# A change to a kernel

A Trainium2 kernel in raw Bass. Each change is traced through the code before it is run; then its result is given, and at the end why.

## The inputs

From the reference program:

~~~python
kernel_name = 'mk_xattn_ffn_d1_seqx_r4_0ca18f'
~~~

The reference program's inputs, by name, type and shape:

~~~text
x: float32 [16, 128, 1024]
ctx_4096: float32 [16, 128, 1024]
L0_xattn_Wq: float32 [512, 128]
L0_xattn_Wk: float32 [512, 128]
L0_xattn_Wv: float32 [512, 128]
L0_xattn_Wo: float32 [128, 512]
L0_xattn_bo: float32 [128]
L0_xattn_g: float32 [1, 128, 1]
L0_ffn_Wq: float32 [64, 1024]
L0_ffn_Wr: float32 [48, 64]
L0_ffn_aux_keys: float32 [256, 64]
L0_ffn_aux_values: float32 [256, 1024]
L0_ffn_Wvd: float32 [64, 1024]
L0_ffn_Wvu: float32 [1024, 64]
L0_ffn_Wu1: float32 [256, 1024]
L0_ffn_bu1: float32 [256]
L0_ffn_Wu2: float32 [1, 256]
L0_ffn_bu2: float32 [1]
L0_ffn_gate_w1: float32 []
L0_ffn_gate_bias: float32 []
L0_ffn_log_rel: float32 [256]
~~~

## The kernel

This version passes the check below. Parts that the changes do not touch are left out, as marked.

~~~python
import concourse.bass as bass
from concourse import mybir
from contextlib import ExitStack
F32 = mybir.dt.float32
F32R = mybir.dt.float32r
ALU = mybir.AluOpType
ACT = mybir.ActivationFunctionType
AX = mybir.AxisListType.X
P = 128
B = 16
C = 128
N = 1024
H, DH = 8, 64
HD = H * DH
T = HD // P
J = N // P
HALF = N // 2
PAIR = 2 * H
EARLY = 8
YB = 4
BY_VECTOR = 4
BLK = 32
QUAD = P // BLK
MOVED = 16 * QUAD * QUAD
LN_EPS = 1e-5
NORM_FLOOR = 1e-24
BOT, RDIM, NSLOT, TOPK, VB = 64, 48, 256, 8, 64
UH = N // 4
UQ = UH + BOT
NEG = -3.0e38
TAU_LOW, TAU_HIGH, EARLY_EXIT = 0.5, 2.0, 0.05
def wait(engine, sem, value):
    if value > 0:
        engine.wait_ge(sem, value)
def place(h):
    return (h % 2) * (H // 2) + h // 2
def attention_ffn_kernel(nc, x, ctx_rows, ctx_cols, WqT_raw, WkT_raw, Wv_rows, WoT_rows, bo_row, g_col, Wuq_cols,
# ... lines 38 to 40 left out
    with ctx:
        def sb(name, shape, dt=F32, scope=ctx):
            return scope.enter_context(nc.sbuf_tensor(name, shape, dt))
        def sem(name):
            return ctx.enter_context(nc.semaphore(name))
        X = sb("x_all", [P, B, N])
# ... lines 47 to 50 left out
        rstd2 = sb("rstd2", [P, B, 1])
        nb2 = sb("nb2", [P, B, 1])
        VV = sb("VV", [P, NSLOT // P, P])
        scoreB = sb("scoreB", [P, 2 * NSLOT])
        q_hd = sb("q_hd", [P, T, N])
        qs_sb = sb("qs_sb", [P, 2, N])
        mt_sb = sb("mt_sb", [P, 2, T, C])
# ... lines 58 to 92 left out
        U = sb("U", [P, H, C], scope=att)
# ... lines 94 to 105 left out
        ffn = ExitStack()
        Wuq_in = sb("Wuq_in", [P, J, UQ], scope=ffn)
        WuqT = [sb(f"WuqT{s}", [P, J, UQ], F32R, ffn) for s in ("_hi", "_lo")]
        q_rows = sb("q_rows", [P, B, P], scope=ffn)
        hbuf = sb("hbuf", [P, 2, N], scope=ffn)
        bu1 = sb("bu1", [P, UH], scope=ffn)
        hT = [sb(f"hT{s}", [P, 2, J, C], F32R, ffn) for s in ("_hi", "_lo")]
        Wu2 = sb("Wu2", [P, UH], scope=ffn)
        units = sb("units", [P, 2, UH], scope=ffn)
        query = sb("query", [P, B, C], scope=ffn)
        WvuT_in = sb("WvuT_in", [P, N], scope=ffn)
        WvuT_hi = sb("WvuT_hi", [P, N], F32R, ffn)
        WvuT_lo = sb("WvuT_lo", [P, N], F32R, ffn)
# ... lines 119 to 128 left out
        learned = sb("learned", [P, B, 1], scope=ffn)
        top8 = sb("top8", [P, 2, TOPK], scope=ffn)
        replaced = sb("replaced", [P, NSLOT], scope=ffn)
        outside = sb("outside", [P, NSLOT], scope=ffn)
        logits = sb("logits", [P, 2, NSLOT], scope=ffn)
        nlmax = sb("nlmax", [P, 2], scope=ffn)
        w_sb = sb("w_sb", [P, 2, NSLOT], scope=ffn)
# ... lines 136 to 144 left out
        y_out = q_hd
        def ps(name, shape):
            return ctx.enter_context(nc.psum_tensor(name, shape, F32))
# ... lines 148 to 153 left out
        def k_psum(b, i):
            return q_slot if b == 0 and i % 2 else k_slot
        def unit_psum(b):
            return gm if b < EARLY else turn[:, b % 2 * HALF:(b % 2 + 1) * HALF]
        def early_step(b, i):
            return 4 * (b - B - 1) + i
        small = [gm[:, :], ob[:, :]]
        w_psum = turn[:, 0:NSLOT]
        z_psum = turn[:, HALF:HALF + C]
        def score_psum(b):
            return k_slot[:, b * HALF:(b + 1) * HALF] if b < 2 else small[b % 2]
        def query_psum(b):
            return q_slot[:, b % 2 * HALF:b % 2 * HALF + P] if b >= B - 2 else small[b % 2][:, 0:P]
        def queries(b):
            if b == B:
                return range(B - 2, B)
            return range(2 * (b - EARLY - 1), 2 * (b - EARLY))
        def last_parts(b):
            return [slice(0, HALF), slice(HALF, N)] if b == B - 1 else [slice(0, N)]
        logtotal_psum = gm[:, HALF - 1:HALF]
        k_weights_in = sem("k_weights_in")
# ... lines 175 to 179 left out
        log_rel_in = sem("log_rel_in")
# ... lines 181 to 186 left out
        out_stored = [sem(f"out_stored{k}") for k in range(YB)]
# ... lines 188 to 198 left out
        score_ready = sem("score_ready")
# ... lines 200 to 255 left out
        y_done = sem("y_done")
        h_T = sem("h_T")
        hT_hi_done = sem("hT_hi_done")
        hT_lo_done = sem("hT_lo_done")
        units_prod = sem("units_prod")
        units_biased = sem("units_biased")
        rows_copied = sem("rows_copied")
        rows_T = sem("rows_T")
        query_done = sem("query_done")
        gelu_done = sem("gelu_done")
        gelu_weighted = sem("gelu_weighted")
        learned_done = sem("learned_done")
        gate_tanh = sem("gate_tanh")
# ... lines 269 to 271 left out
        scores = sem("scores")
        top_step = sem("top_step")
        masked = sem("masked")
        outside_done = sem("outside_done")
        logits_ready = sem("logits_ready")
        w_done = sem("w_done")
        w_T = sem("w_T")
# ... lines 279 to 285 left out
        f_scaled = sem("f_scaled")
        wrec_done = sem("wrec_done")
        oscale_done = sem("oscale_done")
        y_ready = sem("y_ready")
        y_last = sem("y_last")
        block = ctx.enter_context(nc.Block())
        PERIODS = B + 3
        TABLES, FFN_DMAS = 5, 5
        def has(b):
            return 0 <= b < B
        @block.sync
        def _(sp):
            def load_ctx(b):
                wait(sp, ctx_hi_done, b)
                wait(sp, ctx_lo_done, b)
                sp.dma_start(ctx_in[:, :], ctx_rows[b]).then_inc(ctx_loaded, 16)
            def load_ctxT(b):
                wait(sp, g_prod, 2 * (b - 1))
                sp.dma_start(ctxT[:, b % 2, :, :], ctx_cols[b]).then_inc(ctxT_in[b % 2], 16)
            def load_x(b):
                sp.dma_start(X[:, b, :], x[b]).then_inc(x_in[b % 2], 16)
            def move_k(b, half):
                sp.wait_ge(k_T, 4 * b + 2 * half + 2)
                wait(sp, g_prod, 2 * (b - 1) + half + 1)
                for q in range(QUAD):
                    for a in range(QUAD):
                        sp.dma_start(ekT[q * BLK:(q + 1) * BLK, 2 * half:2 * half + 2, a, :],
                                     kt[a * BLK:(a + 1) * BLK, 2 * half:2 * half + 2,
                                        q * J * BLK:(q + 1) * J * BLK]).then_inc(k_moved[half], 16)
# ... lines 315 to 336 left out
            for half in range(2):
                sp.wait_ge(k_moved[half], MOVED * B)
            sp.dma_start(Wuq_in[:, :, :], Wuq_cols).then_inc(wuq_in, 16)
            sp.dma_start(bu1[:, :], bu1_row.broadcast_to([P, UH])).then_inc(ffn_in, 16)
            sp.wait_ge(q_prod, 4 * B)
            sp.wait_ge(g_prod, 2 * B)
            sp.wait_ge(m_prod, B)
            for src, dst in ((Wu2_row.broadcast_to([P, UH]), Wu2[:, :]),
                             (bu2_row.broadcast_to([P, 1]), bu2[:, :]),
                             (gate_w_row.broadcast_to([P, 1]), gate_w[:, :]),
                             (gate_b_row.broadcast_to([P, 1]), gate_b[:, :])):
                sp.dma_start(dst, src).then_inc(ffn_in, 16)
            sp.dma_start(WvuT_in[:, :], WvuT_raw).then_inc(wvu_in, 16)
            for b in range(B - BY_VECTOR):
                sp.wait_ge(y_ready, b + 1)
                sp.dma_start(out[b], y_out[:, b % YB, :]).then_inc(out_stored[b % YB], 16)
            parts = 0
            for b in range(B - BY_VECTOR, B):
                for cols in last_parts(b):
                    parts += 1
                    sp.wait_ge(y_last, parts)
                    sp.dma_start(out[b][:, cols], y_out[:, b % YB, cols]).then_inc(out_stored[b % YB], 16)
            for k in range(YB):
                sp.wait_ge(out_stored[k], 16 * (B // YB + (k == YB - 1)))
        @block.tensor
        def _(pe):
            def product(dst, lhs, rhs):
                nc.tensor.matmul(dst, lhs[0], rhs[0], start=True, stop=False)
                nc.tensor.matmul(dst, lhs[1], rhs[0], start=False, stop=False)
                return nc.tensor.matmul(dst, lhs[0], rhs[1], start=False, stop=True)
            def k_tile(b, i):
                pe.wait_ge(ctx_lo_done, b + 1)
                wait(pe, k_exp, 4 * b + i - (b == 0))
                for n in range(2):
                    cols = slice(n * HALF, (n + 1) * HALF)
                    last = product(k_psum(b, i)[:, cols], [w[:, i * P:(i + 1) * P] for w in WkT],
                                   [ctx_hi[:, b % 2, cols], ctx_lo[:, b % 2, cols]])
                last.then_inc(k_prod, 1)
# ... lines 375 to 402 left out
            def m_product(b):
                pe.wait_ge(g_copied, b + 1)
                for h in range(H):
                    r = DH * (h % 2)
                    last = nc.tensor.matmul(gm[r:r + DH, (h // 2) * C:(h // 2 + 1) * C],
                                            g_sb[:, h * DH:(h + 1) * DH], U[:, place(h), :], start=True, stop=True)
                last.then_inc(m_prod, 1)
# ... lines 410 to 423 left out
            def o_turn(b):
                pe.wait_ge(o_scaled, b + 1)
                for j in range(J):
                    last = nc.tensor.transpose(turn[:, j * P:(j + 1) * P], o_sb[:, b % 2, j, :], ident[:, :])
                last.then_inc(o_T, 1)
            def head_products():
                pe.wait_ge(head_weights_in, 16 * 2)
                for h in range(H):
                    r = DH * (h % 2)
                    last = nc.tensor.matmul(turn[:, place(h) * C:(place(h) + 1) * C], Wv_in[r:r + DH, h // 2, :],
                                            WoT_in[r:r + DH, h // 2, :], start=True, stop=True)
                last.then_inc(u_prod, 1)
# ... lines 436 to 443 left out
            def score_product():
                pe.wait_ge(vv_copied, 1)
                pe.wait_ge(rk_copied, 1)
                nc.tensor.matmul(ob[0:BOT, 0:NSLOT], Wr_in, rkT, start=True, stop=True).then_inc(b1_prod, 1)
# ... lines 448 to 455 left out
            def hidden_products(b, k):
                pe.wait_ge(hT_hi_done, b + 1)
                pe.wait_ge(hT_lo_done, b + 1)
                before = b if b < EARLY else b - 1
                wait(pe, units_biased, before)
                wait(pe, rows_copied, before)
                dst = unit_psum(b)
                for j in range(J):
                    for n, (a, c) in enumerate(((0, 0), (1, 0), (0, 1))):
                        last = nc.tensor.matmul(dst[:, 0:UQ], hT[a][:, k, j, :], WuqT[c][:, j, :],
                                                start=(j == 0 and n == 0), stop=(j == J - 1 and n == 2))
                last.then_inc(units_prod, 1)
            def query_transpose(b, k):
                pe.wait_ge(rows_copied, max(b, EARLY - 1) + 1)
                wait(pe, query_done, b - 1)
                nc.tensor.transpose(query_psum(b), q_rows[:, b, :], ident[:, :]).then_inc(rows_T, 1)
            def score(b):
                pe.wait_ge(query_done, b + 1)
                if b >= 4:
                    pe.wait_ge(masked, b - 1)
                nc.tensor.matmul(score_psum(b), query[:, b, :], scoreB[:, :], start=True, stop=True).then_inc(scores, 1)
            def hidden_step(b):
                if b == EARLY + 5:
                    pe.wait_ge(logsum_done, 1)
                    pe.wait_ge(query_done, 2 * (b - EARLY - 1))
                    nc.tensor.matmul(logtotal_psum, ones[:, :], logsum[:, :], start=True, stop=True).then_inc(logtotal, 1)
                if b + 1 < B:
                    if b == 0:
                        pe.wait_ge(q_sub, 4 * B)
                    h_transpose(b + 1, (b + 1) % 2)
                if b < B:
                    if b == 0:
                        pe.wait_ge(mt_copied, B)
                        pe.wait_ge(wuq_hi, 1)
                        pe.wait_ge(wuq_lo, 1)
                    if b == EARLY:
                        pe.wait_ge(x1_done, B)
                    if b < B - 1:
                        hidden_products(b, b % 2)
                if b > EARLY:
                    if b == EARLY + 1:
                        pe.wait_ge(units_biased, EARLY)
                        pe.wait_ge(o_copied, 2 * B)
                        pe.wait_ge(query_ones, 1)
                    if b == EARLY + 5:
                        pe.wait_ge(normv_step, 1)
                    for n in queries(b):
                        query_transpose(n, n % 2)
                if b == B - 2:
                    pe.wait_ge(log_rel_in, 16 * 2)
                    for n in range(2):
                        score(n)
                if b == B - 1:
                    hidden_products(b, b % 2)
                    pe.wait_ge(query_done, B - 2)
                    for n in range(2, 4):
                        score(n)
            copies = {q_turn: (q_copied, 4), o_turn: (x1_done, 1)}
            used = []
            def take_turn(user, b, i=0):
                if used:
                    before, n = used.pop()
                    pe.wait_ge(copies[before][0], n)
                used.append((user, copies[user][1] * b + i + 1))
# ... lines 520 to 567 left out
            def w_transpose(b, k):
                pe.wait_ge(w_done, b + 1)
                wait(pe, wT_copied, b)
                for s in range(NSLOT // P):
                    last = nc.tensor.transpose(w_psum[:, s * C:(s + 1) * C], w_sb[:, k, s * P:(s + 1) * P],
                                               ident[:, :])
                last.then_inc(w_T, 1)
            def z_product(b, k):
                pe.wait_ge(wT_copied, b + 1)
                wait(pe, z_split, b)
                for s in range(NSLOT // P):
                    last = nc.tensor.matmul(z_psum, VV[:, s, :], wT[:, k, s, :], start=(s == 0),
                                            stop=(s == NSLOT // P - 1))
                last.then_inc(z_prod, 1)
            def f_product(b, k):
                pe.wait_ge(z_split, b + 1)
                if b == 0:
                    pe.wait_ge(logits_ready, 2)
                if b - 2 < B - BY_VECTOR:
                    wait(pe, f_scaled, b - 1)
                else:
                    pe.wait_ge(y_last, b - 2 - (B - BY_VECTOR) + 1)
                for n in range(2):
                    cols = slice(n * HALF, (n + 1) * HALF)
                    nc.tensor.matmul(slot[k][:, cols], zT[:, k, :], WvuT_hi[:, cols], start=True, stop=False)
                    last = nc.tensor.matmul(slot[k][:, cols], zT[:, k, :], WvuT_lo[:, cols], start=False, stop=True)
                last.then_inc(f_prod, 1)
            pe.wait_ge(units_biased, B)
            pe.wait_ge(rows_copied, B)
            pe.wait_ge(query_done, B)
            pe.wait_ge(wvu_hi, 1)
            pe.wait_ge(wvu_lo, 1)
            for i in range(1, B + 3):
                if 4 <= i + 1 < B:
                    score(i + 1)
                if has(i - 2):
                    z_product(i - 2, i % 2)
                if has(i - 1):
                    w_transpose(i - 1, (i - 1) % 2)
                if has(i - 3):
                    f_product(i - 3, (i - 3) % 2)
        @block.scalar
        def _(act):
            def ctx_high(b):
                act.wait_ge(ctx_loaded, 16 * (b + 1))
                wait(act, k_prod, 4 * (b - 1))
                nc.scalar.copy(ctx_hi[:, b % 2, :], ctx_in[:, :]).then_inc(ctx_hi_done, 1)
            def x_layernorm(b):
                act.wait_ge(x_rstd, b + 1)
                act.wait_ge(x_nb, b + 1)
                wait(act, x_split, b)
                nc.scalar.activation(xn[:, :], X[:, b, :], ACT.Identity, bias=nb[:, :],
                                     scale=rstd[:, :]).then_inc(x_norm, 1)
            def x_high(b):
                act.wait_ge(x_norm, b + 1)
                wait(act, q_prod, 4 * (b - 1))
                nc.scalar.copy(xn_hi[:, b % 2, :], xn[:, :]).then_inc(x_hi, 1)
            def k_exponential(b, i):
                act.wait_ge(k_max, 4 * b + i + 1)
                wait(act, k_T, 4 * b + i - 1)
                wait(act, krec_done, b - 1)
                nc.scalar.activation(ek[:, i % 2, :], k_psum(b, i)[:, :], ACT.Exp, bias=nkm[:, i:i + 1],
                                     accum_out=ksum[:, b % 2, i:i + 1]).then_inc(k_exp, 1)
            def g_copy(b):
                act.wait_ge(g_prod, 2 * (b + 1))
                wait(act, m_prod, b)
                nc.scalar.copy(g_sb[:, :], gm[:, :]).then_inc(g_copied, 1)
            def q_exponential(b, i):
                act.wait_ge(q_sub, 4 * b + i + 1)
                nc.scalar.activation(qs_sb[:, i % 2, :], qs_sb[:, i % 2, :], ACT.Exp).then_inc(q_exp, 1)
            def q_copy(b, i):
                act.wait_ge(q_T, 4 * b + i + 1)
                wait(act, o_prod, 4 * (b - 1) + i + 1)
                nc.scalar.copy(q_hd[:, :, 2 * i * P:2 * (i + 1) * P],
                               turn[:, :].rearrange("p (t n) -> p t n", t=T)).then_inc(q_copied, 1)
            def o_copy(b, half):
                act.wait_ge(o_prod, 4 * b + 2 * (half + 1))
                wait(act, o_T, b - 1)
                wait(act, l2_sum, 2 * b)
                nc.scalar.copy(o_sb[:, b % 2, 4 * half:4 * half + 4, :],
                               ob[:, :].rearrange("p (j c) -> p j c", c=C)).then_inc(o_copied, 1)
# ... lines 649 to 656 left out
            def mt_scale(b):
                act.wait_ge(m_prod, b + 1)
                act.wait_ge(kscale_done, b + 1)
                wait(act, o_prod, 4 * (b - 1))
                for t in range(T):
                    last = nc.scalar.mul(mt_sb[:, b % 2, t, :], gm[:, t * C:(t + 1) * C], kscale[:, t:t + 1])
                last.then_inc(mt_copied, 1)
            def h_scale(b, k):
                act.wait_ge(nb2_done, b + 1)
                wait(act, h_T, b - 1)
                wait(act, y_done, b - 1)
                nc.scalar.activation(hbuf[:, k, :], X[:, b, :], ACT.Identity, bias=nb2[:, b, :],
                                     scale=rstd2[:, b, :]).then_inc(h_done, 1)
            def hT_high(b, k):
                act.wait_ge(h_T, b + 1)
                wait(act, units_prod, b - 1)
                nc.scalar.copy(hT[0][:, k, :, :], slot[k][:, :].rearrange("p (j c) -> p j c", j=J)).then_inc(hT_hi_done, 1)
            def unit_gelu(b, k):
                act.wait_ge(units_biased, b + 1)
                nc.scalar.activation(units[:, k, :], units[:, k, :], ACT.Gelu_apprx_tanh).then_inc(gelu_done, 1)
            def unit_sum(b, k):
                act.wait_ge(gelu_weighted, b + 1)
                nc.scalar.activation(units[:, k, :], units[:, k, :], ACT.Identity,
                                     accum_out=learned[:, b, :]).then_inc(learned_done, 1)
            def hidden_step(b):
                if b == 0:
                    act.wait_ge(q_prod, 4 * B)
                    act.wait_ge(m_prod, B)
                    hT_high(0, 0)
                if b + 1 < B:
                    hT_high(b + 1, (b + 1) % 2)
                if has(b - 1):
                    unit_gelu(b - 1, (b - 1) % 2)
                if b + 2 < B:
                    h_scale(b + 2, b % 2)
                if b == EARLY + 3:
                    act.wait_ge(varh_step, 2)
                    nc.scalar.activation(logv[:, :], varh[:, :], ACT.Ln, bias=ones[:, 0:1]).then_inc(logv_done, 1)
                if 0 < b < B:
                    unit_sum(b - 1, (b - 1) % 2)
# ... lines 697 to 767 left out
            def softmax_exp(b, k):
                act.wait_ge(logits_ready, b + 1)
                wait(act, w_T, b - 1)
                nc.scalar.activation(w_sb[:, k, :], logits[:, k, :], ACT.Exp, bias=nlmax[:, k:k + 1],
                                     accum_out=wsum[:, b, :]).then_inc(w_done, 1)
            def wT_copy(b, k):
                act.wait_ge(w_T, b + 1)
                wait(act, z_prod, b - 1)
                nc.scalar.copy(wT[:, k, :, :].rearrange("p s c -> p (s c)"), w_psum).then_inc(wT_copied, 1)
            def zT_copy(b, k):
                act.wait_ge(z_prod, b + 1)
                wait(act, f_prod, b - 1)
                nc.scalar.copy(zT[:, k, :], z_psum).then_inc(z_copied, 1)
            def f_scale(b, k):
                act.wait_ge(oscale_done, b // 2 + 1)
                act.wait_ge(f_prod, b + 1)
                wait(act, out_stored[b % YB], 16 * (b // YB))
                nc.scalar.mul(y_out[:, b % YB, :], slot[k][:, :], oscale[:, b, :]).then_inc(f_scaled, 1)
            for i in range(1, B + 2):
                if has(i - 1):
# ... lines 788 to 791 left out
                    act.wait_ge(half3_done, 1)
                    nc.scalar.activation(ga[:, :], learned[:, :, 0], ACT.Tanh, bias=half3[:, 0:1],
                                         scale=0.5).then_inc(gate_tanh, 1)
                if i == 3:
                    act.wait_ge(gate_arg, 1)
                    nc.scalar.activation(gb[:, :], ga[:, :], ACT.Tanh, bias=half3[:, 2:3],
                                         scale=half3[:, 1:2]).then_inc(gate_tanh, 1)
                if 0 <= i - 4 < B - BY_VECTOR:
                    f_scale(i - 4, i % 2)
                if has(i - 2):
                    zT_copy(i - 2, i % 2)
                if has(i - 1):
                    wT_copy(i - 1, (i - 1) % 2)
        @block.gpsimd
        def _(pool):
            def ctx_low(b):
                pool.wait_ge(ctx_hi_done, b + 1)
                nc.gpsimd.tensor_tensor(ctx_lo[:, b % 2, :], ctx_in[:, :], ctx_hi[:, b % 2, :].bitcast(F32),
                                        ALU.subtract).then_inc(ctx_lo_done, 1)
            def rstd_pow(b):
                pool.wait_ge(x_mv, b + 1)
                wait(pool, x_norm, b)
                wait(pool, x_nb, b)
                nc.gpsimd.tensor_scalar(ve[:, :], mv1[:, 1:2], LN_EPS, None, ALU.add).then_inc(x_ve, 1)
                pool.wait_ge(x_ve, b + 1)
                nc.gpsimd.tensor_tensor(rstd[:, :], ve[:, :], half_neg[:, 0:1], ALU.pow).then_inc(x_rstd, 1)
            def x_low(b):
                pool.wait_ge(x_hi, b + 1)
                nc.gpsimd.tensor_tensor(xn_lo[:, b % 2, :], xn[:, :], xn_hi[:, b % 2, :].bitcast(F32),
                                        ALU.subtract).then_inc(x_split, 1)
            def q_scale(b, i):
                pool.wait_ge(q_rec, 4 * b + i + 1)
                e = qs_sb[:, i % 2, :].rearrange("p (m d) -> p m d", d=DH)
                nc.gpsimd.tensor_tensor(e, e, qrec[:, i % 2, :].unsqueeze(2).broadcast_to([P, PAIR, DH]),
                                        ALU.mult).then_inc(q_mul, 1)
            def mt_bias(b):
                pool.wait_ge(mt_copied, b + 1)
                pool.wait_ge(bo_halved, 1)
                nc.gpsimd.tensor_tensor(mt_sb[:, b % 2, 0, :], mt_sb[:, b % 2, 0, :], bo_bc[:, :],
                                        ALU.add).then_inc(mt_biased, 1)
# ... lines 832 to 839 left out
            def rstd2_pow(b):
                pool.wait_ge(mv2_done, b + 1)
                nc.gpsimd.tensor_scalar(ve2[:, :], mv2[:, b, 1:2], LN_EPS, None, ALU.add).then_inc(ve2_done, 1)
                pool.wait_ge(ve2_done, b + 1)
                nc.gpsimd.tensor_tensor(rstd2[:, b, :], ve2[:, :], half_neg[:, 0:1], ALU.pow).then_inc(rstd2_done, 1)
            def hidden_sum(b):
                pool.wait_ge(h_done, b + 1)
                nc.gpsimd.tensor_tensor(X[:, b, :], X[:, b, :], hbuf[:, b % 2, :], ALU.add).then_inc(y_done, 1)
# ... lines 848 to 886 left out
            rstd2_pow(B - 1)
            def output_scale(b):
                pool.wait_ge(wrec_done, b // 2 + 1)
                pool.wait_ge(gate_done, 1)
                nc.gpsimd.tensor_tensor(oscale[:, b:b + 2, :], wrec[:, b:b + 2, :], gate[:, b:b + 2, :],
                                        ALU.mult).then_inc(oscale_done, 1)
            for b in range(EARLY, B):
                hidden_sum(b)
                if b == EARLY + 2:
                    pool.wait_ge(wvu_hi, 1)
                    nc.gpsimd.tensor_tensor(WvuT_lo[:, :], WvuT_in[:, :], WvuT_hi[:, :].bitcast(F32),
                                            ALU.subtract).then_inc(wvu_lo, 1)
            output_scale(0)
            for b in range(B - BY_VECTOR):
                if b % 2 == 0:
                    output_scale(b + 2)
                pool.wait_ge(f_scaled, b + 1)
                pool.wait_ge(y_done, b + 1)
                nc.gpsimd.tensor_tensor(y_out[:, b % YB, :], y_out[:, b % YB, :], X[:, b, :],
                                        ALU.add).then_inc(y_ready, 1)
            output_scale(B - 2)
        @block.vector
        def _(dve):
            V = nc.vector
# ... lines 911 to 918 left out
            def x_bias(b):
                dve.wait_ge(x_rstd, b + 1)
                wait(dve, x_norm, b)
                V.scalar_tensor_tensor(nb[:, :], mv1[:, 0:1], -1.0, rstd[:, :], ALU.mult,
                                       ALU.mult).then_inc(x_nb, 1)
            def k_maximum(b, i):
                dve.wait_ge(k_prod, 4 * b + i + 1)
                V.tensor_reduce(nkm[:, i:i + 1], k_psum(b, i)[:, :], AX, ALU.max, negate=True).then_inc(k_max, 1)
            def k_turn(b, i):
                dve.wait_ge(k_exp, 4 * b + i + 1)
                wait(dve, k_moved[i // 2], MOVED * b)
                V.transpose(kt[:, i, :], ek[:, i % 2, :]).then_inc(k_T, 1)
            def k_scale(b):
                dve.wait_ge(k_exp, 4 * (b + 1))
                V.reciprocal(krec[:, :], ksum[:, b % 2, :]).then_inc(krec_done, 1)
                dve.wait_ge(krec_done, b + 1)
                wait(dve, mt_copied, b)
                V.tensor_scalar_mul(kscale[:, :], krec[:, :], float(DH) ** -0.5).then_inc(kscale_done, 1)
# ... lines 937 to 955 left out
            def residual(b):
                dve.wait_ge(o_T, b + 1)
                V.scalar_tensor_tensor(X[:, b, :], turn[:, :], gs[:, :], X[:, b, :], ALU.mult,
                                       ALU.add).then_inc(x1_done, 1)
            def statistics(b):
                dve.wait_ge(x1_done, b + 1)
                wait(dve, mv2_done, b)
                for s in range(2):
                    V.bn_stats(st2[:, 6 * s:6 * s + 6], X[:, b, s * HALF:(s + 1) * HALF]).then_inc(stats2, 1)
                dve.wait_ge(stats2, 2 * (b + 1))
                V.bn_aggr(mv2[:, b, :], st2[:, :]).then_inc(mv2_done, 1)
            def scale_bias(b):
                dve.wait_ge(rstd2_done, b + 1)
                dve.wait_ge(mv2_done, b + 1)
                V.scalar_tensor_tensor(nb2[:, b, :], mv2[:, b, 0:1], -1.0, rstd2[:, b, :], ALU.mult,
                                       ALU.mult).then_inc(nb2_done, 1)
            def hT_low(b, k):
                dve.wait_ge(hT_hi_done, b + 1)
                wait(dve, units_prod, b - 1)
                V.tensor_tensor(hT[1][:, k, :, :], slot[k][:, :].rearrange("p (j c) -> p j c", j=J),
                                hT[0][:, k, :, :].bitcast(F32), ALU.subtract).then_inc(hT_lo_done, 1)
            def unit_bias(b, k):
                dve.wait_ge(units_prod, b + 1)
                wait(dve, learned_done, b - 1)
                V.tensor_tensor(units[:, k, :], unit_psum(b)[:, 0:UH], bu1[:, :], ALU.add).then_inc(units_biased, 1)
            def query_rows(b):
                V.tensor_copy(q_rows[:, b, 0:BOT], unit_psum(b)[:, UH:UQ]).then_inc(rows_copied, 1)
            def query_copy(b, k):
                dve.wait_ge(rows_T, b + 1)
                V.tensor_copy(query[:, b, :], query_psum(b)).then_inc(query_done, 1)
            def unit_weights(b, k):
                dve.wait_ge(gelu_done, b + 1)
                V.tensor_tensor(units[:, k, :], units[:, k, :], Wu2[:, :], ALU.mult).then_inc(gelu_weighted, 1)
            def log_mean():
                dve.wait_ge(logtotal, 1)
                V.tensor_scalar(logmean[:, :], logtotal_psum, 1.0 / (B * C), 1e-6, ALU.mult, ALU.add).then_inc(normv_step, 1)
                dve.wait_ge(normv_step, 1)
                V.reciprocal(logrec[:, :], logmean[:, :]).then_inc(normv_step, 1)
                dve.wait_ge(normv_step, 2)
                V.tensor_scalar(varh[:, :], logv[:, :], logrec[:, :], 0.5, ALU.mult, ALU.mult).then_inc(normv_step, 1)
                dve.wait_ge(normv_step, 3)
                V.tensor_scalar_add(normv[:, :], varh[:, :], 1.25).then_inc(normv_step, 1)
            def gate_argument():
                dve.wait_ge(normv_step, 4)
                dve.wait_ge(gate_tanh, 1)
                V.scalar_tensor_tensor(gb[:, :], ga[:, :], 1.25, normv[:, :], ALU.mult, ALU.add).then_inc(gate_step, 1)
                dve.wait_ge(gate_step, 1)
                V.tensor_scalar(ga[:, :], gb[:, :], 0.0, 5.0, ALU.max, ALU.min).then_inc(gate_step, 1)
                dve.wait_ge(gate_step, 2)
                V.tensor_scalar(gb[:, :], ga[:, :], -TAU_LOW, 1.0 / (TAU_HIGH - TAU_LOW), ALU.add,
                                ALU.mult).then_inc(gate_step, 1)
                dve.wait_ge(gate_step, 3)
                V.tensor_scalar(ga[:, :], gb[:, :], 0.0, 1.0, ALU.max, ALU.min).then_inc(gate_arg, 1)
            def gate_value():
                dve.wait_ge(gate_tanh, 2)
                V.tensor_scalar(ga[:, :], gb[:, :], 0.5, 0.5, ALU.mult, ALU.add).then_inc(gate_step, 1)
                dve.wait_ge(gate_step, 4)
                V.scalar_tensor_tensor(gate[:, :, 0], ga[:, :], EARLY_EXIT, ga[:, :], ALU.is_ge,
                                       ALU.mult).then_inc(gate_done, 1)
            def top_max(b):
                dve.wait_ge(scores, b + 1)
                V.max(top8[:, b % 2, :], score_psum(b)[:, 0:NSLOT]).then_inc(top_step, 1)
            def top_replace(b):
                dve.wait_ge(top_step, 2 * b + 1)
                wait(dve, outside_done, b)
                V.match_replace(replaced[:, :], top8[:, b % 2, :], score_psum(b)[:, 0:NSLOT], NEG).then_inc(top_step, 1)
            def top_mask(b):
                dve.wait_ge(top_step, 2 * b + 2)
                wait(dve, masked, b)
                V.tensor_tensor(outside[:, :], replaced[:, :], score_psum(b)[:, 0:NSLOT],
                                ALU.is_equal).then_inc(outside_done, 1)
            def top_logits(b):
                dve.wait_ge(outside_done, b + 1)
                wait(dve, w_done, b - 1)
                V.scalar_tensor_tensor(logits[:, b % 2, :], outside[:, :], NEG, score_psum(b)[:, NSLOT:2 * NSLOT],
                                       ALU.mult, ALU.add).then_inc(masked, 1)
            def logit_max(b):
                dve.wait_ge(masked, b + 1)
                V.tensor_reduce(nlmax[:, b % 2:b % 2 + 1], logits[:, b % 2, :], AX, ALU.max,
                                negate=True).then_inc(logits_ready, 1)
            def weight_reciprocal(b):
                dve.wait_ge(w_done, b + 2)
                V.reciprocal(wrec[:, b:b + 2, :], wsum[:, b:b + 2, :]).then_inc(wrec_done, 1)
            def z_low(b, k):
                dve.wait_ge(z_copied, b + 1)
                V.tensor_tensor(zT[VB:P, k, :], z_psum[VB:P, :], zT[VB:P, k, :].bitcast(F32),
                                ALU.subtract).then_inc(z_split, 1)
            def finish(b, k):
                dve.wait_ge(oscale_done, b // 2 + 1)
                dve.wait_ge(f_prod, b + 1)
                dve.wait_ge(y_done, b + 1)
                wait(dve, out_stored[b % YB], 16 * (b // YB))
                for cols in last_parts(b):
                    V.scalar_tensor_tensor(y_out[:, b % YB, cols], slot[k][:, cols], oscale[:, b, :], X[:, b, cols],
                                           ALU.mult, ALU.add).then_inc(y_last, 1)
            def hidden_step(b):
                if b == 0:
                    dve.wait_ge(ffn_in, 16 * FFN_DMAS)
                    for half in range(2):
                        dve.wait_ge(k_moved[half], MOVED * B)
                    hT_low(0, 0)
                if b + 1 < B:
                    hT_low(b + 1, (b + 1) % 2)
                if b == B - 1:
                    top_max(0)
                    top_replace(0)
                    for n in queries(b):
                        query_copy(n, n % 2)
                    top_mask(0)
                    top_max(1)
                    top_logits(0)
                if b == B:
                    top_replace(1)
                    top_mask(1)
                    top_logits(1)
                if has(b - 1):
                    unit_weights(b - 1, (b - 1) % 2)
                if b == B - 1:
                    logit_max(0)
                if b == B:
                    logit_max(1)
                    top_max(2)
                if b < B:
                    unit_bias(b, b % 2)
                    query_rows(b)
                if EARLY < b < B - 1:
                    for n in queries(b):
                        query_copy(n, n % 2)
            def weights_low(weights, raw, done):
                dve.wait_ge(done, 1)
                V.tensor_tensor(weights[1][:, :], raw, weights[0][:, :].bitcast(F32), ALU.subtract).then_inc(done, 1)
            weights_low(WkT, WkT_in, k_weights)
            dve.wait_ge(ctx_hi_done, 1)
            V.tensor_tensor(ctx_lo[:, 0, :], ctx_in[:, :], ctx_hi[:, 0, :].bitcast(F32),
                            ALU.subtract).then_inc(ctx_lo_done, 1)
            x_statistics(0)
            weights_low(WqT, WqT_in, q_weights)
# ... lines 1093 to 1132 left out
            last.then_inc(half3_done, 1)
            V.tensor_tensor(varh[:, :], mv2[:, :, 1], rstd2[:, :, 0], ALU.mult).then_inc(varh_step, 1)
            dve.wait_ge(varh_step, 1)
            V.tensor_tensor(varh[:, :], varh[:, :], rstd2[:, :, 0], ALU.mult).then_inc(varh_step, 1)
            for b in range(EARLY, B + 1):
                if b == EARLY + 1:
# ... lines 1139 to 1143 left out
                if b == EARLY + 5:
                    log_mean()
                hidden_step(b)
            for i in range(2, B + 3):
                if i < B:
                    top_replace(i)
                if i == 2:
                    for n in queries(B):
                        query_copy(n, n % 2)
                if has(i - 3):
                    z_low(i - 3, (i - 3) % 2)
                if i < B:
                    top_mask(i)
                if i + 1 < B:
                    top_max(i + 1)
                if i < B:
                    top_logits(i)
                if i % 2 == 0 and i <= B:
                    weight_reciprocal(i - 2)
                if i < B:
                    logit_max(i)
                if i == 2:
                    gate_argument()
                if i == 3:
                    gate_value()
                if B - BY_VECTOR <= i - 4:
                    finish(i - 4, i % 2)
            finish(B - 1, (B - 1) % 2)
INPUTS = ["x", "ctx_4096", "L0_xattn_Wq", "L0_xattn_Wk", "L0_xattn_Wv", "L0_xattn_Wo", "L0_xattn_bo", "L0_xattn_g",
# ... lines 1173 to 1177 left out
    def tiles(m):
        return m.reshape(-1, P, m.shape[1]).transpose(1, 0, 2)
    def row(name):
        return a[name].reshape(1, -1)
# ... lines 1182 to 1207 left out
def kernel(**inputs):
# ... lines 1209 to 1213 left out
    aps = {n: nc.dram_tensor(n, a.shape, mybir.dt.from_np(a.dtype), kind="ExternalInput").ap()
           for n, a in arrays.items()}
    out = nc.dram_tensor("out", (B, C, N), F32, kind="ExternalOutput").ap()
# ... lines 1217 to 1220 left out
~~~

## The check

Each version is built for the chip and then run in the instruction-level simulator with its race detector on. The run must end, and the outputs must be finite and agree with the reference within bounds. A version can fail by a data race, a semaphore race, a deadlock, NaN or inf, wrong values, a read of memory that it has not written, or a refusal by the build. The simulator fills memory that was never written with NaN and refuses most reads of bytes that still belong to an earlier tile.

## Change 1, to the kernel above

~~~diff
--- before.py
+++ after.py
@@ -18,7 +18,7 @@
 PAIR = 2 * H
 EARLY = 8
 YB = 4
-BY_VECTOR = 4
+BY_VECTOR = (4, 8, 12, 13, 14, 15)
 BLK = 32
 QUAD = P // BLK
 MOVED = 16 * QUAD * QUAD
@@ -27,7 +27,7 @@
 BOT, RDIM, NSLOT, TOPK, VB = 64, 48, 256, 8, 64
 UH = N // 4
 UQ = UH + BOT
-NEG = -3.0e38
+FAR = 3.0e38
 TAU_LOW, TAU_HIGH, EARLY_EXIT = 0.5, 2.0, 0.05
 def wait(engine, sem, value):
     if value > 0:
@@ -51,7 +51,9 @@
         rstd2 = sb("rstd2", [P, B, 1])
         nb2 = sb("nb2", [P, B, 1])
         VV = sb("VV", [P, NSLOT // P, P])
-        scoreB = sb("scoreB", [P, 2 * NSLOT])
+        with ExitStack() as whole:
+            scoreB = sb("scoreB", [P, 2 * NSLOT], scope=whole)
+        score_lo = sb("score_lo", [P, 2 * NSLOT], F32R)
         q_hd = sb("q_hd", [P, T, N])
         qs_sb = sb("qs_sb", [P, 2, N])
         mt_sb = sb("mt_sb", [P, 2, T, C])
@@ -106,13 +108,15 @@
         ffn = ExitStack()
         Wuq_in = sb("Wuq_in", [P, J, UQ], scope=ffn)
         WuqT = [sb(f"WuqT{s}", [P, J, UQ], F32R, ffn) for s in ("_hi", "_lo")]
-        q_rows = sb("q_rows", [P, B, P], scope=ffn)
+        with ExitStack() as whole:
+            q_rows = sb("q_rows", [P, B, P], scope=whole)
+        query_lo = sb("query_lo", [P, B, C], F32R, ffn)
         hbuf = sb("hbuf", [P, 2, N], scope=ffn)
         bu1 = sb("bu1", [P, UH], scope=ffn)
         hT = [sb(f"hT{s}", [P, 2, J, C], F32R, ffn) for s in ("_hi", "_lo")]
         Wu2 = sb("Wu2", [P, UH], scope=ffn)
         units = sb("units", [P, 2, UH], scope=ffn)
-        query = sb("query", [P, B, C], scope=ffn)
+        query_hi = sb("query_hi", [P, B, C], F32R, ffn)
         WvuT_in = sb("WvuT_in", [P, N], scope=ffn)
         WvuT_hi = sb("WvuT_hi", [P, N], F32R, ffn)
         WvuT_lo = sb("WvuT_lo", [P, N], F32R, ffn)
@@ -129,7 +133,7 @@
         learned = sb("learned", [P, B, 1], scope=ffn)
         top8 = sb("top8", [P, 2, TOPK], scope=ffn)
         replaced = sb("replaced", [P, NSLOT], scope=ffn)
-        outside = sb("outside", [P, NSLOT], scope=ffn)
+        score_hi = sb("score_hi", [P, 2 * NSLOT], F32R, ffn)
         logits = sb("logits", [P, 2, NSLOT], scope=ffn)
         nlmax = sb("nlmax", [P, 2], scope=ffn)
         w_sb = sb("w_sb", [P, 2, NSLOT], scope=ffn)
@@ -168,6 +172,8 @@
             if b == B:
                 return range(B - 2, B)
             return range(2 * (b - EARLY - 1), 2 * (b - EARLY))
+        def own(b):
+            return sum((n in BY_VECTOR) == (b in BY_VECTOR) for n in range(b + 1))
         def last_parts(b):
             return [slice(0, HALF), slice(HALF, N)] if b == B - 1 else [slice(0, N)]
         logtotal_psum = gm[:, HALF - 1:HALF]
@@ -261,7 +267,9 @@
         units_biased = sem("units_biased")
         rows_copied = sem("rows_copied")
         rows_T = sem("rows_T")
+        query_hi_done = sem("query_hi_done")
         query_done = sem("query_done")
+        score_split = sem("score_split")
         gelu_done = sem("gelu_done")
         gelu_weighted = sem("gelu_weighted")
         learned_done = sem("learned_done")
@@ -272,7 +280,6 @@
         scores = sem("scores")
         top_step = sem("top_step")
         masked = sem("masked")
-        outside_done = sem("outside_done")
         logits_ready = sem("logits_ready")
         w_done = sem("w_done")
         w_T = sem("w_T")
@@ -347,15 +354,14 @@
                              (gate_b_row.broadcast_to([P, 1]), gate_b[:, :])):
                 sp.dma_start(dst, src).then_inc(ffn_in, 16)
             sp.dma_start(WvuT_in[:, :], WvuT_raw).then_inc(wvu_in, 16)
-            for b in range(B - BY_VECTOR):
-                sp.wait_ge(y_ready, b + 1)
-                sp.dma_start(out[b], y_out[:, b % YB, :]).then_inc(out_stored[b % YB], 16)
-            parts = 0
-            for b in range(B - BY_VECTOR, B):
-                for cols in last_parts(b):
-                    parts += 1
-                    sp.wait_ge(y_last, parts)
-                    sp.dma_start(out[b][:, cols], y_out[:, b % YB, cols]).then_inc(out_stored[b % YB], 16)
+            for b in range(B):
+                if b in BY_VECTOR:
+                    for n, cols in enumerate(last_parts(b)):
+                        sp.wait_ge(y_last, own(b) + n)
+                        sp.dma_start(out[b][:, cols], y_out[:, b % YB, cols]).then_inc(out_stored[b % YB], 16)
+                else:
+                    sp.wait_ge(y_ready, own(b))
+                    sp.dma_start(out[b], y_out[:, b % YB, :]).then_inc(out_stored[b % YB], 16)
             for k in range(YB):
                 sp.wait_ge(out_stored[k], 16 * (B // YB + (k == YB - 1)))
         @block.tensor
@@ -471,9 +477,14 @@
                 nc.tensor.transpose(query_psum(b), q_rows[:, b, :], ident[:, :]).then_inc(rows_T, 1)
             def score(b):
                 pe.wait_ge(query_done, b + 1)
+                pe.wait_ge(score_split, 2)
+                if b < 2:
+                    pe.wait_ge(hT_hi_done, B - 1)
+                    pe.wait_ge(hT_lo_done, B - 1)
                 if b >= 4:
                     pe.wait_ge(masked, b - 1)
-                nc.tensor.matmul(score_psum(b), query[:, b, :], scoreB[:, :], start=True, stop=True).then_inc(scores, 1)
+                product(score_psum(b), [query_hi[:, b, :], query_lo[:, b, :]],
+                        [score_hi[:, :], score_lo[:, :]]).then_inc(scores, 1)
             def hidden_step(b):
                 if b == EARLY + 5:
                     pe.wait_ge(logsum_done, 1)
@@ -490,6 +501,9 @@
                         pe.wait_ge(wuq_lo, 1)
                     if b == EARLY:
                         pe.wait_ge(x1_done, B)
+                    if b == B - 2:
+                        for n in range(2):
+                            score(n)
                     if b < B - 1:
                         hidden_products(b, b % 2)
                 if b > EARLY:
@@ -501,10 +515,6 @@
                         pe.wait_ge(normv_step, 1)
                     for n in queries(b):
                         query_transpose(n, n % 2)
-                if b == B - 2:
-                    pe.wait_ge(log_rel_in, 16 * 2)
-                    for n in range(2):
-                        score(n)
                 if b == B - 1:
                     hidden_products(b, b % 2)
                     pe.wait_ge(query_done, B - 2)
@@ -583,10 +593,10 @@
                 pe.wait_ge(z_split, b + 1)
                 if b == 0:
                     pe.wait_ge(logits_ready, 2)
-                if b - 2 < B - BY_VECTOR:
-                    wait(pe, f_scaled, b - 1)
-                else:
-                    pe.wait_ge(y_last, b - 2 - (B - BY_VECTOR) + 1)
+                if b == 1:
+                    pe.wait_ge(query_done, B)
+                if b >= 2:
+                    pe.wait_ge(y_last if b - 2 in BY_VECTOR else f_scaled, own(b - 2))
                 for n in range(2):
                     cols = slice(n * HALF, (n + 1) * HALF)
                     nc.tensor.matmul(slot[k][:, cols], zT[:, k, :], WvuT_hi[:, cols], start=True, stop=False)
@@ -594,18 +604,17 @@
                 last.then_inc(f_prod, 1)
             pe.wait_ge(units_biased, B)
             pe.wait_ge(rows_copied, B)
-            pe.wait_ge(query_done, B)
             pe.wait_ge(wvu_hi, 1)
             pe.wait_ge(wvu_lo, 1)
             for i in range(1, B + 3):
                 if 4 <= i + 1 < B:
                     score(i + 1)
+                if has(i - 3):
+                    f_product(i - 3, (i - 3) % 2)
                 if has(i - 2):
                     z_product(i - 2, i % 2)
                 if has(i - 1):
                     w_transpose(i - 1, (i - 1) % 2)
-                if has(i - 3):
-                    f_product(i - 3, (i - 3) % 2)
         @block.scalar
         def _(act):
             def ctx_high(b):
@@ -792,14 +801,14 @@
                     act.wait_ge(half3_done, 1)
                     nc.scalar.activation(ga[:, :], learned[:, :, 0], ACT.Tanh, bias=half3[:, 0:1],
                                          scale=0.5).then_inc(gate_tanh, 1)
-                if i == 3:
+                if has(i - 4) and i - 4 not in BY_VECTOR:
+                    f_scale(i - 4, i % 2)
+                if has(i - 2):
+                    zT_copy(i - 2, i % 2)
+                if i == 2:
                     act.wait_ge(gate_arg, 1)
                     nc.scalar.activation(gb[:, :], ga[:, :], ACT.Tanh, bias=half3[:, 2:3],
                                          scale=half3[:, 1:2]).then_inc(gate_tanh, 1)
-                if 0 <= i - 4 < B - BY_VECTOR:
-                    f_scale(i - 4, i % 2)
-                if has(i - 2):
-                    zT_copy(i - 2, i % 2)
                 if has(i - 1):
                     wT_copy(i - 1, (i - 1) % 2)
         @block.gpsimd
@@ -897,14 +906,14 @@
                     nc.gpsimd.tensor_tensor(WvuT_lo[:, :], WvuT_in[:, :], WvuT_hi[:, :].bitcast(F32),
                                             ALU.subtract).then_inc(wvu_lo, 1)
             output_scale(0)
-            for b in range(B - BY_VECTOR):
-                if b % 2 == 0:
+            for b in range(B):
+                if b % 2 == 0 and b + 2 < B:
                     output_scale(b + 2)
-                pool.wait_ge(f_scaled, b + 1)
-                pool.wait_ge(y_done, b + 1)
-                nc.gpsimd.tensor_tensor(y_out[:, b % YB, :], y_out[:, b % YB, :], X[:, b, :],
-                                        ALU.add).then_inc(y_ready, 1)
-            output_scale(B - 2)
+                if b not in BY_VECTOR:
+                    pool.wait_ge(f_scaled, own(b))
+                    pool.wait_ge(y_done, b + 1)
+                    nc.gpsimd.tensor_tensor(y_out[:, b % YB, :], y_out[:, b % YB, :], X[:, b, :],
+                                            ALU.add).then_inc(y_ready, 1)
         @block.vector
         def _(dve):
             V = nc.vector
@@ -980,9 +989,21 @@
                 V.tensor_tensor(units[:, k, :], unit_psum(b)[:, 0:UH], bu1[:, :], ALU.add).then_inc(units_biased, 1)
             def query_rows(b):
                 V.tensor_copy(q_rows[:, b, 0:BOT], unit_psum(b)[:, UH:UQ]).then_inc(rows_copied, 1)
-            def query_copy(b, k):
-                dve.wait_ge(rows_T, b + 1)
-                V.tensor_copy(query[:, b, :], query_psum(b)).then_inc(query_done, 1)
+            def query_split(b):
+                for n in b:
+                    dve.wait_ge(rows_T, n + 1)
+                    V.tensor_copy(query_hi[:, n, :], query_psum(n)).then_inc(query_hi_done, 1)
+                for n in b:
+                    dve.wait_ge(query_hi_done, n + 1)
+                    V.tensor_tensor(query_lo[:, n, :], query_psum(n), query_hi[:, n, :].bitcast(F32),
+                                    ALU.subtract).then_inc(query_done, 1)
+            def score_halves():
+                dve.wait_ge(score_ready, 2)
+                dve.wait_ge(log_rel_in, 16 * 2)
+                V.tensor_copy(score_hi[:, :], scoreB[:, :]).then_inc(score_split, 1)
+                dve.wait_ge(score_split, 1)
+                V.tensor_tensor(score_lo[:, :], scoreB[:, :], score_hi[:, :].bitcast(F32),
+                                ALU.subtract).then_inc(score_split, 1)
             def unit_weights(b, k):
                 dve.wait_ge(gelu_done, b + 1)
                 V.tensor_tensor(units[:, k, :], units[:, k, :], Wu2[:, :], ALU.mult).then_inc(gelu_weighted, 1)
@@ -1017,18 +1038,13 @@
                 V.max(top8[:, b % 2, :], score_psum(b)[:, 0:NSLOT]).then_inc(top_step, 1)
             def top_replace(b):
                 dve.wait_ge(top_step, 2 * b + 1)
-                wait(dve, outside_done, b)
-                V.match_replace(replaced[:, :], top8[:, b % 2, :], score_psum(b)[:, 0:NSLOT], NEG).then_inc(top_step, 1)
-            def top_mask(b):
+                wait(dve, masked, b)
+                V.match_replace(replaced[:, :], top8[:, b % 2, :], score_psum(b)[:, 0:NSLOT], FAR).then_inc(top_step, 1)
+            def top_logits(b):
                 dve.wait_ge(top_step, 2 * b + 2)
-                wait(dve, masked, b)
-                V.tensor_tensor(outside[:, :], replaced[:, :], score_psum(b)[:, 0:NSLOT],
-                                ALU.is_equal).then_inc(outside_done, 1)
-            def top_logits(b):
-                dve.wait_ge(outside_done, b + 1)
                 wait(dve, w_done, b - 1)
-                V.scalar_tensor_tensor(logits[:, b % 2, :], outside[:, :], NEG, score_psum(b)[:, NSLOT:2 * NSLOT],
-                                       ALU.mult, ALU.add).then_inc(masked, 1)
+                V.scalar_tensor_tensor(logits[:, b % 2, :], replaced[:, :], FAR, score_psum(b)[:, NSLOT:2 * NSLOT],
+                                       ALU.subtract, ALU.add).then_inc(masked, 1)
             def logit_max(b):
                 dve.wait_ge(masked, b + 1)
                 V.tensor_reduce(nlmax[:, b % 2:b % 2 + 1], logits[:, b % 2, :], AX, ALU.max,
@@ -1057,30 +1073,32 @@
                 if b + 1 < B:
                     hT_low(b + 1, (b + 1) % 2)
                 if b == B - 1:
-                    top_max(0)
-                    top_replace(0)
-                    for n in queries(b):
-                        query_copy(n, n % 2)
-                    top_mask(0)
-                    top_max(1)
-                    top_logits(0)
-                if b == B:
                     top_replace(1)
-                    top_mask(1)
+                    query_split(queries(b))
                     top_logits(1)
                 if has(b - 1):
                     unit_weights(b - 1, (b - 1) % 2)
+                if b == B - 2:
+                    top_max(0)
+                    top_replace(0)
+                    top_max(1)
+                    top_logits(0)
+                    logit_max(0)
                 if b == B - 1:
-                    logit_max(0)
-                if b == B:
                     logit_max(1)
-                    top_max(2)
                 if b < B:
                     unit_bias(b, b % 2)
                     query_rows(b)
                 if EARLY < b < B - 1:
-                    for n in queries(b):
-                        query_copy(n, n % 2)
+                    query_split(queries(b))
+                if b == EARLY + 2:
+                    score_halves()
+                if b == B:
+                    top_max(2)
+                    top_replace(2)
+                    top_max(3)
+                    top_logits(2)
+                    logit_max(2)
             def weights_low(weights, raw, done):
                 dve.wait_ge(done, 1)
                 V.tensor_tensor(weights[1][:, :], raw, weights[0][:, :].bitcast(F32), ALU.subtract).then_inc(done, 1)
@@ -1144,29 +1162,29 @@
                 if b == EARLY + 5:
                     log_mean()
                 hidden_step(b)
-            for i in range(2, B + 3):
+            gate_argument()
+            top_replace(3)
+            z_low(0, 0)
+            top_logits(3)
+            gate_value()
+            logit_max(3)
+            weight_reciprocal(0)
+            query_split(queries(B))
+            top_max(4)
+            for i in range(4, B + 3):
                 if i < B:
                     top_replace(i)
-                if i == 2:
-                    for n in queries(B):
-                        query_copy(n, n % 2)
-                if has(i - 3):
-                    z_low(i - 3, (i - 3) % 2)
-                if i < B:
-                    top_mask(i)
                 if i + 1 < B:
                     top_max(i + 1)
                 if i < B:
                     top_logits(i)
+                if has(i - 3):
+                    z_low(i - 3, (i - 3) % 2)
+                if i < B:
+                    logit_max(i)
                 if i % 2 == 0 and i <= B:
                     weight_reciprocal(i - 2)
-                if i < B:
-                    logit_max(i)
-                if i == 2:
-                    gate_argument()
-                if i == 3:
-                    gate_value()
-                if B - BY_VECTOR <= i - 4:
+                if i - 4 in BY_VECTOR:
                     finish(i - 4, i % 2)
             finish(B - 1, (B - 1) % 2)
 INPUTS = ["x", "ctx_4096", "L0_xattn_Wq", "L0_xattn_Wk", "L0_xattn_Wv", "L0_xattn_Wo", "L0_xattn_bo", "L0_xattn_g",
~~~

### Trace

1. The hunks in order.
 - `BY_VECTOR` becomes a tuple and `NEG` becomes `FAR = 3.0e38`.
 - `scoreB` is allocated in a scope that closes at once, and `score_lo` (F32R, [P, 512]) follows. `q_rows` and `query_lo` are paired the same way.
 - `query` becomes `query_hi` (F32R). `outside` [P, 256] becomes `score_hi` [P, 512].
 - `own(b)` is added. Semaphores `query_hi_done` and `score_split` are added, and `outside_done` goes.
 - SP stores use `own`. `score` becomes three products, and scores 0 and 1 move ahead of `hidden_products(14)`.
 - `f_product` gets new waits and moves before `z_product`. The global `query_done` wait goes.
 - ScalarE's second gate tanh moves to i == 2. The Pool loop covers all b.
 - VectorE gets `query_split`, `score_halves`, a shorter top-8 chain and a new tail order.

2. Space and aliases. `scoreB` and `score_lo` are both 512·4 = 2048 bytes; `q_rows` and `query_lo` are both 16·128·4 = 8192. Net growth is 1024 bytes, from `score_hi`. The total cannot be formed because allocation lines are left out. Is it safe if each pair shares bytes?
 - `score_halves` first copies `scoreB` to `score_hi` and waits `score_split` 1. It then writes `score_lo` from `scoreB`, element on element.
 - `query_split` writes `query_lo[:, n, :]` after `rows_T` n+1, so the transpose of `q_rows[:, n, :]` has read it. `query_rows(b)` writes row b, while step b splits 2(b−9) and 2(b−9)+1. At b=10 these are 2 and 3; at b=14, 10 and 11; at b=15, 12 and 13. All those rows are already transposed, and no printed line reads them again as `q_rows`.

3. Does `score_hi`, written at step 10 and not at the end, strike a live attention buffer? VectorE waited `ffn_in` 80 at step 0. SP issued four of those DMAs after `q_prod` 64, `g_prod` 32 and `m_prod` 16. By step 8 PE also requires `x1_done` 16. The attention products are over by then.

4. `score_halves` waits `score_ready` 2 and `log_rel_in` 32. The increments of both are in left-out lines, so whether they arrive by step 10 is not shown. PE used to wait `log_rel_in` itself; it now gets that through `score_split` 2.

5. Operands. The F32R halves are written by `tensor_copy` and `tensor_tensor`, as `hT_low` does for `hT[1]`. Each instruction has at most one PSUM input. `product` writes 512 fp32, one 2 KiB bank, with start on the first product only. It adds hi·hi, lo·hi and hi·lo, dropping only lo·lo.

6. Masking. `match_replace` puts 3e38 at the top eight. For those, (3e38 − 3e38) + logit = logit. Elsewhere score − 3e38 + logit is about −3e38, inside the fp32 range, and its exponential is 0. The old mask gave the same two cases.

7. Could `query_split` deadlock, since it wants both transposes before any `query_done`? For the pair (10, 11) the transposes wait `query_done` 9 and 10. The pair (8, 9) already gave 10, so both run. The next pair waits 11 and 12, after both reads of each bank. At step 13 `logtotal` waits 8, and queries 0 to 7 are then fully read.

8. Scores 0 and 1 in `k_slot`. At step 14 PE does `h_transpose(15, 1)`, then score(0), which waits `hT_hi_done` and `hT_lo_done` 15, so `slot[0]` of b=14 has been read (`slot` itself is in left-out lines; its roles follow from the uses). VectorE does `hT_low(15)`, `unit_weights(13)`, then `top_max(0)`; PE issued the score before `hidden_products(14)`, so there is no cycle. `f_product(0)` waits `logits_ready` 2, after both scores are read.

9. `top_step` order is max0, replace0, max1, replace1, max2, replace2, max3, replace3, max4. `top_logits(0)` waits 2 with max1 already issued. Can max1 supply the second count? The Trainium skill's PSUM page calls VectorE's queue strict FIFO, and all these increments ride on that engine's instructions, so replace0 comes before max1. `top_replace(3)` wants 7 and `top_logits(3)` wants 8; the counts match. `replaced` is guarded by `masked` b. Scores b ≥ 4 wait `masked` b−1, which ends every read of score b−2 in that bank.

10. Tail start. At step 16 `top_logits(2)` waits `w_done` 1. Exp(0) needs `logits_ready` 1, given at step 14. Its call is in left-out lines near the head of ScalarE's loop. If `unit_sum(15)` precedes it, `unit_weights(15)` was issued before `top_logits(2)`. `gate_argument` wants `gate_tanh` 1, an earlier ScalarE instruction. ScalarE at i=2 does `zT_copy(0)`, waits `gate_arg`, does the tanh, then `wT_copy(1)`. VectorE issues `gate_argument` before `z_low(0)`; `top_logits(3)` needs exp(1), and `gate_value` needs tanh 2. PE's `z_product(0)` needs only `wT_copied` 1. No loop of waits appears.

11. The removed PE wait on `query_done` B. Queries 14 and 15 live in `q_slot`. Its next writer is `f_product(1)` at i=4, which waits `query_done` B. VectorE runs `query_split(14, 15)` before `top_max(4)`, and neither needs `f_product(1)`. Scores 4 and up use `gm` and `ob`; `query_done` 14 was awaited before score(2). `w_psum` and `z_psum` are separate banks of `turn`, after `units_biased` and `rows_copied` 16.

12. Middle trip i=8. PE does score(9) with `masked` 8, then `f_product(5)` with `z_split` 6. VectorE does `top_replace(8)`, `top_max(9)`, `top_logits(8)` needing `w_done` 7, then `z_low(5)` from `z_product(5)` at PE i=7. Putting `f_product` first on PE therefore waits on nothing behind it. `finish(4)` then needs `f_prod` 5 (PE i=7), `oscale_done` 3 and `out_stored[0]` 16. Pool reaches `output_scale(4)` at b=2, after `f_scaled` 2.

13. `own` counts. `f_scaled` serves 0,1,2,3,5,6,7,9,10,11: ten. `y_last` serves 4→1, 8→2, 12→3, 13→4, 14→5, 15→6 and 7. `f_product(6)` waits `y_last` 1 (VectorE i=8, before PE i=9 needs it). `f_product(15)` waits 4. SP's last waits are 6 and 7. `finish(8)` needs `out_stored[0]` 32, after SP stored 4. `f_scale(9)` needs `out_stored[1]` 32. Pool emits `output_scale` 0, 2, …, 14: eight, the last at b=12; `finish(15)` wants 8. The last VectorE trip, i=18, does `finish(14, 0)`.

14. Weighing. No printed line leaves a read unordered or a count unreachable. Unseen are uses of the old names and the sources of `score_ready`. The riskiest new access is `query_lo` over `q_rows`; `dve.wait_ge(rows_T, n + 1)` closes it. The next is `f_product(1)` into `q_slot`, closed by `pe.wait_ge(query_done, B)`. The forecast is a pass.

Verdict before the run: it passes the check (chance of passing: 82 in 100).

### Result

The version passed the check. It also gave the right result on a Trainium2 chip.

## Why change 1 passed

A near version deadlocked:

~~~text
DeadlockException: Deadlock detected!
simulate(): machine quiescent with 6 timeline(s) still parked — deadlock:
  Core 0: DVE waits for PE, PE waits for DVE.
  Core 0: DVE is stuck at I-8699 (Max, kernel.py:1038): scores (Sem206) is 5 and must be >= 6. PE I-4466 (Matmult, kernel.py:372) would add 1, but comes 8 instructions after I-4456, where PE is stuck; 10 more instructions would add to it.
  Core 0: PE is stuck at I-4456 (EventSemaphore, just before kernel.py:602): z_split (Sem215) is 1 and must be >= 2. DVE I-8704 (TensorTensor, kernel.py:1057) would add 1, but comes 3 instructions after I-8699, where DVE is stuck; 14 more instructions would add to it.
[cut]
~~~

From that version to this one:

~~~diff
--- before.py
+++ after.py
@@ -608,8 +608,8 @@
             pe.wait_ge(wvu_lo, 1)
             for i in range(1, B + 3):
+                if 4 <= i + 1 < B:
+                    score(i + 1)
                 if has(i - 3):
                     f_product(i - 3, (i - 3) % 2)
-                if 4 <= i + 1 < B:
-                    score(i + 1)
                 if has(i - 2):
                     z_product(i - 2, i % 2)
~~~

The place most easily broken is the order of calls in PE's last loop. `score(i + 1)` stands ahead of `f_product(i - 3)`, and that order holds the version up.

At i = 4 VectorE issues `top_replace(4)`, `top_max(5)`, `top_logits(4)`, then `z_low(1)`. `top_max(5)` waits `scores` 6, which only `score(5)` supplies. `f_product(1)` waits `z_split` 2, which only `z_low(1)` supplies.

In the passing order PE issues `score(5)` first, needing only `query_done` 6, `score_split` 2 and `masked` 4. `top_logits(3)` gives `masked` 4 before VectorE's loop starts. So `top_max(5)` can run, `z_low(1)` follows, and `f_product(1)` is released.

The near version has only those two calls swapped. Its message shows PE stuck at I-4456 with `z_split` 1 of 2. VectorE is stuck at I-8699 with `scores` 5 of 6. The score's increment, I-4466, lies behind PE's wait, and `z_low`'s, I-8704, lies behind the Max. The message prints both sides of the cycle; the call indices follow from the counts.

The rule comes from the code and the message: each engine takes its own waits in program order, so an increment behind a blocked wait never comes.

The trace in hindsight. The forecast was right. Step 12 decided it: it places `score(9)` before `f_product(5)` on PE, and `top_max(9)` before `z_low(5)` on VectorE.

Step 12 then says "Putting `f_product` first on PE therefore waits on nothing behind it". That is false: `score(i + 1)` comes first, and `f_product` only precedes `z_product` and `w_transpose`. With `f_product` really first, the near version stopped at i = 4, waiting on the score behind it.

Step 14 ranks `query_lo` over `q_rows` as the riskiest and leaves this order out.

Steps 4 and 10 leaned on left-out lines, the sources of `score_ready` and `log_rel_in` and the place of the exp calls. Step 8 inferred the slots' roles, and step 2 could form no space total. The pass shows that these doubts caused no failure in the simulator, and the chip run gave the right result.

To carry over. When calls are reordered in one engine's loop, pair each wait with the increment that meets it and check that the other engine can reach that increment without needing anything still behind the wait, starting with the first trip in which the loops of both engines make these calls (here i = 4, where VectorE's loop begins; PE's calls are all active from i = 3).
